# A change to a kernel

A Trainium2 kernel in Tile. Each change is traced through the code before it is run; then its result is given, and at the end why.

## The inputs

From the reference program:

~~~python
kernel_name = 'mk_sandwich_d1_jaxref_r4_2120cc'
_drawn_inputs = setup_inputs
def setup_inputs(seed: int=0):
    np.random.seed(seed)
    _w = jnp.asarray
    def _L0_attn_setup():
        import jax, jax.numpy as jnp
        import numpy as np
        DIM = 512
        HIDDEN = 1024
        BATCH = 4
        SEQ = 512
        key = jax.random.key(seed)
        ks = jax.random.split(key, 4)
        scale_in = 1.0 / np.sqrt(DIM)
        scale_out = 1.0 / np.sqrt(HIDDEN)
        return {'x': jax.random.normal(ks[0], (BATCH, SEQ, DIM), dtype=jnp.float32), 'W_in': jax.random.normal(ks[1], (HIDDEN, DIM), dtype=jnp.float32) * scale_in, 'b_in': jnp.zeros((HIDDEN,), dtype=jnp.float32), 'W_out': jax.random.normal(ks[2], (DIM, HIDDEN), dtype=jnp.float32) * scale_out, 'b_out': jnp.zeros((DIM,), dtype=jnp.float32), 'gamma': jnp.ones((HIDDEN,), dtype=jnp.float32), 'beta': jnp.zeros((HIDDEN,), dtype=jnp.float32)}
    _L0_attn_in = _L0_attn_setup()
    def _L0_ffn_setup():
        import jax, jax.numpy as jnp
        import numpy as np
        B, S, H, I = (1, 64, 512, 1536)
        def _quantized_matmul(x, w, scale):
            wq = w.astype(jnp.float8_e4m3fn).astype(x.dtype)
            y = jnp.einsum('bsi,io->bso', x, wq)
            return y * scale
        key = jax.random.key(seed)
        ks = jax.random.split(key, 7)
        return {'x': jax.random.normal(ks[0], (B, S, H), dtype=jnp.float32), 'gate_w': jax.random.normal(ks[1], (H, I), dtype=jnp.float32) * 0.02, 'up_w': jax.random.normal(ks[2], (H, I), dtype=jnp.float32) * 0.02, 'down_w': jax.random.normal(ks[3], (I, H), dtype=jnp.float32) * 0.02, 'gate_scale': jax.random.uniform(ks[4], (I,), dtype=jnp.float32, minval=0.5, maxval=1.5), 'up_scale': jax.random.uniform(ks[5], (I,), dtype=jnp.float32, minval=0.5, maxval=1.5), 'down_scale': jax.random.uniform(ks[6], (H,), dtype=jnp.float32, minval=0.5, maxval=1.5)}
    _L0_ffn_in = _L0_ffn_setup()
    _d = {'L0_attn_x': _L0_attn_in['x'], 'L0_attn_W_in': _L0_attn_in['W_in'], 'L0_attn_b_in': _L0_attn_in['b_in'], 'L0_attn_W_out': _L0_attn_in['W_out'], 'L0_attn_b_out': _L0_attn_in['b_out'], 'L0_attn_gamma': _L0_attn_in['gamma'], 'L0_attn_beta': _L0_attn_in['beta'], 'L0_ffn_gate_w': _L0_ffn_in['gate_w'], 'L0_ffn_up_w': _L0_ffn_in['up_w'], 'L0_ffn_down_w': _L0_ffn_in['down_w'], 'L0_ffn_gate_scale': _L0_ffn_in['gate_scale'], 'L0_ffn_up_scale': _L0_ffn_in['up_scale'], 'L0_ffn_down_scale': _L0_ffn_in['down_scale']}
    _x0 = _d['L0_attn_x']
    _d['L0_attn_x'] = jax.random.normal(jax.random.fold_in(jax.random.key(seed), 1), (2, 1024, 512), dtype=_x0.dtype)
    del _x0
    return _d
def setup_inputs(seed=0):
    import zlib
    import numpy as np
    out = dict(_drawn_inputs(seed))
    spreads = {'L0_attn_b_in': (0.0, 0.1),
     'L0_attn_b_out': (0.0, 0.1),
     'L0_attn_gamma': (1.0, 0.2),
     'L0_attn_beta': (0.0, 0.1)}
    factors = {}
    for name, (base, spread) in spreads.items():
        noise = np.random.default_rng([zlib.crc32(name.encode()), seed]).standard_normal(out[name].shape)
        drawn = base * np.exp(spread * noise) if base else spread * noise
        out[name] = jnp.asarray(drawn.astype(out[name].dtype))
    for name, factor in factors.items():
        out[name] = (out[name] * factor).astype(out[name].dtype)
    return out
~~~

## The kernel

This version passes the check below.

~~~python
from contextlib import ExitStack
import concourse.bass as bass
import concourse.tile as tile
from concourse import mybir
from concourse._compat import with_exitstack
from concourse.masks import make_identity
F32 = mybir.dt.float32
I32 = mybir.dt.int32
AF = mybir.ActivationFunctionType
ALU = mybir.AluOpType
PSUM = bass.MemoryType.PSUM
P = 128
EPS = 1e-5
EXP_MASK = 0x7F800000
HALF_BIT = 0x00400000
MAGIC_MIN = 1.5 * 2.0**14
F8_OVER = 1.58e33
@with_exitstack
def rnn_then_quantized_glu(
    ctx: ExitStack,
    tc: tile.TileContext,
    x: bass.AP,
    w_in: bass.AP,
    w_out: bass.AP,
    per_hidden: bass.AP,
    per_ffn: bass.AP,
    b_out: bass.AP,
    down_scale: bass.AP,
    gate_w: bass.AP,
    up_w: bass.AP,
    down_w: bass.AP,
    out: bass.AP,
):
    nc = tc.nc
    B, S, D = x.shape
    H = w_in.shape[1]
    I = gate_w.shape[1]
    ND, NH, NI = D // P, H // P, I // P
    T = P
    NCHUNK = S // T
    J = NH * B
    N = B * T
    const = ctx.enter_context(tc.tile_pool(name="const", bufs=1))
    weights = ctx.enter_context(tc.tile_pool(name="weights", bufs=1))
    xpool = ctx.enter_context(tc.tile_pool(name="xpool", bufs=3))
    seqp = ctx.enter_context(tc.tile_pool(name="seqp", bufs=2))
    work = ctx.enter_context(tc.tile_pool(name="work", bufs=2))
    small = ctx.enter_context(tc.tile_pool(name="small", bufs=4))
    fpool = ctx.enter_context(tc.tile_pool(name="fpool", bufs=NI + 4))
    ps_t = ctx.enter_context(tc.tile_pool(name="ps_t", bufs=1, space=PSUM))
    ps_u = ctx.enter_context(tc.tile_pool(name="ps_u", bufs=2, space=PSUM))
    ps_y = ctx.enter_context(tc.tile_pool(name="ps_y", bufs=2, space=PSUM))
    ps_g = ctx.enter_context(tc.tile_pool(name="ps_g", bufs=3, space=PSUM))
    x_tiles = {}
    def load_x(c):
        xt = xpool.tile([P, B, D], F32, tag="x", name=f"x_{c}")
        nc.sync.dma_start(out=xt, in_=x[:, c * T : (c + 1) * T, :].rearrange("b p d -> p b d"))
        x_tiles[c] = xt
    load_x(0)
    hid = const.tile([P, 3, NH], F32, name="hid")
    nc.sync.dma_start(out=hid, in_=per_hidden)
    win_sb = weights.tile([P, ND, H], F32, name="win_sb")
    for dc in range(ND):
        nc.sync.dma_start(out=win_sb[:, dc, :], in_=w_in[dc * P : (dc + 1) * P, :])
    load_x(1)
    gate_sb = weights.tile([P, ND, I], F32, name="gate_sb")
    up_sb = weights.tile([P, ND, I], F32, name="up_sb")
    down_sb = weights.tile([P, NI, D], F32, name="down_sb")
    wout_sb = weights.tile([P, NH, D], F32, name="wout_sb")
    for dst, src in ((gate_sb, gate_w), (up_sb, up_w)):
        for dc in range(ND):
            nc.sync.dma_start(out=dst[:, dc, :], in_=src[dc * P : (dc + 1) * P, :])
    for g in range(NI // 4):
        nc.sync.dma_start(
            out=down_sb[:, 4 * g : 4 * g + 4, :],
            in_=down_w[4 * g * P : (4 * g + 4) * P, :].rearrange("(c p) d -> p c d", p=P),
        )
    nc.sync.dma_start(out=wout_sb, in_=w_out.rearrange("(c p) d -> p c d", p=P))
    ffs = const.tile([P, 2, NI], F32, name="ffs")
    nc.sync.dma_start(out=ffs, in_=per_ffn)
    bout_bc = const.tile([P, D], F32, name="bout_bc")
    nc.sync.dma_start(out=bout_bc, in_=b_out.partition_broadcast(P))
    dsc_bc = const.tile([P, D], F32, name="dsc_bc")
    nc.sync.dma_start(out=dsc_bc, in_=down_scale.partition_broadcast(P))
    ident = const.tile([P, P], F32, name="ident")
    make_identity(nc, ident)
    mhalf = const.tile([P, 1], F32, name="mhalf")
    nc.vector.memset(mhalf, -0.5)
    bias_u = const.tile([P, NH], F32, name="bias_u")
    nc.vector.tensor_tensor(bias_u, hid[:, 0, :], hid[:, 1, :], ALU.add)
    coef = const.tile([P, NH, B, 2], F32, name="coef")
    nc.vector.memset(coef, 0.0)
    for b in range(B):
        nc.vector.tensor_copy(coef[:, :, b, 1], hid[:, 2, :])
    coef2 = coef.rearrange("p h b k -> p (h b k)")
    def stats(src):
        st = small.tile([P, nc.vector.BN_STATS_DIM], F32, tag="st", name="st")
        nc.vector.bn_stats(st, src)
        mv = small.tile([P, nc.vector.BN_AGGR_DIM], F32, tag="mv", name="mv", bufs=6)
        nc.vector.bn_aggr(mv, st)
        var = small.tile([P, 1], F32, tag="var", name="var")
        nc.gpsimd.tensor_scalar(var, mv[:, 1:2], EPS, None, ALU.add)
        rstd = small.tile([P, 1], F32, tag="rstd", name="rstd", bufs=6)
        nc.gpsimd.tensor_tensor(rstd, var, mhalf, ALU.pow)
        return mv, rstd
    def normed(dst, src, mv_rstd):
        mv, rstd = mv_rstd
        nc.vector.tensor_scalar(dst, src, mv[:, 0:1], rstd, ALU.subtract, ALU.mult)
    def transposed(dst, src, b):
        pt = ps_t.tile([P, ND, P], F32, tag="pt", name="pt")
        for dc in range(ND):
            nc.tensor.transpose(pt[:, dc, :], src[:, dc * P : (dc + 1) * P], ident)
        nc.scalar.copy(dst[:, :, b * P : (b + 1) * P], pt)
    def quantize_units(w):
        flat = w.rearrange("p c n -> p (c n)")
        units = []
        for s in range(0, flat.shape[1], 512):
            ws = flat[:, s : s + 512]
            def unit(ws=ws):
                m = work.tile([P, 512], F32, tag="qm", name="qm")
                t = work.tile([P, 512], F32, tag="qt", name="qt")
                nc.scalar.activation(t, ws, AF.Copy, scale=2.0**20)
                nc.vector.tensor_scalar(
                    m.bitcast(I32), t.bitcast(I32), EXP_MASK, HALF_BIT, ALU.bitwise_and, ALU.bitwise_or
                )
                nc.vector.scalar_tensor_tensor(t, m, MAGIC_MIN, ws, ALU.max, ALU.add)
                nc.vector.scalar_tensor_tensor(m, m, MAGIC_MIN, t, ALU.max, ALU.subtract)
                nc.vector.scalar_tensor_tensor(t, m, F8_OVER, m, ALU.mult, ALU.mult)
                nc.vector.scalar_tensor_tensor(ws, t, 0.0, m, ALU.mult, ALU.subtract)
            units.append(unit)
        return units
    pairs = {}
    def pre_units(c):
        xt = x_tiles[c]
        held = {}
        def first():
            held["xT"] = work.tile([P, ND, N], F32, tag="xT", name=f"xT_{c}")
            pairs[c] = seqp.tile([P, T + 1, J, 2], F32, tag="pairs", name=f"pairs_{c}")
        def stat(b):
            held["s", b] = stats(xt[:, b, :])
        def norm(b):
            held["n", b] = work.tile([P, D], F32, tag="xn", name=f"xn_{c}_{b}")
            normed(held["n", b], xt[:, b, :], held["s", b])
        def trans(b):
            transposed(held["xT"], held["n", b], b)
        def mm(hc):
            pu = held["u", hc] = ps_u.tile([P, N], F32, tag="pu", name=f"pu_{c}_{hc}")
            for dc in range(ND):
                nc.tensor.matmul(
                    pu,
                    lhsT=win_sb[:, dc, hc * P : (hc + 1) * P],
                    rhs=held["xT"][:, dc, :],
                    start=(dc == 0),
                    stop=(dc == ND - 1),
                )
        def evac(hc):
            nc.scalar.activation(
                pairs[c][:, 0:T, hc * B : (hc + 1) * B, 1].rearrange("p t b -> p b t"),
                held["u", hc].rearrange("p (b t) -> p b t", b=B),
                AF.Identity,
                bias=bias_u[:, hc : hc + 1],
            )
        def step(hc):
            if hc < NH:
                mm(hc)
            if hc >= 1:
                evac(hc - 1)
        units = [first]
        units += [lambda b=b: stat(b) for b in range(B)]
        units += [lambda b=b: norm(b) for b in range(B)]
        units += [lambda b=b: trans(b) for b in range(B)]
        units += [lambda hc=hc: step(hc) for hc in range(NH + 1)]
        return units
    def y_units(c):
        xt = x_tiles[c]
        held = {}
        def mm(b):
            py = held["p", b] = ps_y.tile([P, D], F32, tag="py", name=f"py_{c}_{b}")
            for hc in range(NH):
                nc.tensor.matmul(
                    py,
                    lhsT=pairs[c][:, 1 : T + 1, hc * B + b, 0],
                    rhs=wout_sb[:, hc, :],
                    start=(hc == 0),
                    stop=(hc == NH - 1),
                )
        def evac(b):
            y = held["y", b] = work.tile([P, D], F32, tag="y", name=f"y_{c}_{b}")
            nc.vector.tensor_tensor(y, held["p", b], bout_bc, ALU.add)
            held["s", b] = stats(y)
        def resid(b):
            y = held["y", b]
            normed(y, y, held["s", b])
            nc.vector.tensor_tensor(xt[:, b, :], xt[:, b, :], y, ALU.add)
        return (
            [lambda b=b: mm(b) for b in range(B)]
            + [lambda b=b: evac(b) for b in range(B)]
            + [lambda b=b: resid(b) for b in range(B)]
        )
    def ffn_units(c):
        x1 = x_tiles[c]
        held = {}
        def first():
            held["hT"] = work.tile([P, ND, N], F32, tag="xT", name=f"hT_{c}")
        def stat(b):
            held["s", b] = stats(x1[:, b, :])
        def norm(b):
            held["n", b] = work.tile([P, D], F32, tag="xn", name=f"h_{c}_{b}")
            normed(held["n", b], x1[:, b, :], held["s", b])
        def trans(b):
            transposed(held["hT"], held["n", b], b)
        def mm(fc):
            pg = held["g", fc] = ps_g.tile([P, 2, N], F32, tag="pg", name=f"pg_{c}_{fc}")
            for k, w in enumerate((gate_sb, up_sb)):
                for dc in range(ND):
                    nc.tensor.matmul(
                        pg[:, k, :],
                        lhsT=w[:, dc, fc * P : (fc + 1) * P],
                        rhs=held["hT"][:, dc, :],
                        start=(dc == 0),
                        stop=(dc == ND - 1),
                    )
        def evac(fc):
            pg = held["g", fc]
            g = work.tile([P, N], F32, tag="gate", name=f"gate_{c}_{fc}")
            nc.scalar.activation(g, pg[:, 0, :], AF.Silu, scale=ffs[:, 0, fc : fc + 1])
            f = held["f", fc] = fpool.tile([P, N], F32, tag="f", name=f"f_{c}_{fc}")
            nc.vector.scalar_tensor_tensor(f, pg[:, 1, :], ffs[:, 1, fc : fc + 1], g, ALU.mult, ALU.mult)
        def step(fc):
            if fc < NI:
                mm(fc)
            if fc >= 1:
                evac(fc - 1)
        def down(b):
            pd = held["d", b] = ps_y.tile([P, D], F32, tag="py", name=f"pd_{c}_{b}")
            for fc in range(NI):
                nc.tensor.matmul(
                    pd,
                    lhsT=held["f", fc][:, b * P : (b + 1) * P],
                    rhs=down_sb[:, fc, :],
                    start=(fc == 0),
                    stop=(fc == NI - 1),
                )
        def devac(b):
            o = held["o", b] = work.tile([P, D], F32, tag="o", name=f"o_{c}_{b}")
            nc.vector.tensor_tensor(o, held["d", b], dsc_bc, ALU.mult)
            held["t", b] = stats(o)
        def fin(b):
            o = held["o", b]
            normed(o, o, held["t", b])
            nc.vector.tensor_tensor(o, o, x1[:, b, :], ALU.add)
            nc.sync.dma_start(out=out[b, c * T : (c + 1) * T, :], in_=o)
        units = [first]
        for f, n in ((stat, B), (norm, B), (trans, B), (step, NI + 1), (down, B), (devac, B), (fin, B)):
            units += [lambda f=f, i=i: f(i) for i in range(n)]
        return units
    for unit in pre_units(0):
        unit()
    nc.vector.memset(pairs[0][:, 0, :, 0], 0.0)
    for c in range(NCHUNK):
        units = []
        if c == 0:
            units += quantize_units(gate_sb) + quantize_units(up_sb)
        if c >= 1:
            units += y_units(c - 1)
        if c + 1 < NCHUNK:
            units += pre_units(c + 1)
        if c == 0:
            units += quantize_units(down_sb)
        if c >= 1:
            units += ffn_units(c - 1)
        if 1 <= c and c + 2 < NCHUNK:
            units.append(lambda c=c: load_x(c + 2))
        if c == 0 and NCHUNK > 2:
            load_x(2)
        done = 0
        for t in range(T):
            z = small.tile([P, J, 2], F32, tag="z", name=f"z_{c}_{t}")
            nc.vector.tensor_tensor_scan(
                z.rearrange("p j k -> p (j k)"),
                coef2,
                pairs[c][:, t, :, :].rearrange("p j k -> p (j k)"),
                0.0,
                ALU.mult,
                ALU.add,
            )
            if t == T - 1 and c + 1 < NCHUNK:
                for unit in units[done:]:
                    unit()
                done = len(units)
                nc.scalar.activation(pairs[c + 1][:, 0, :, 0], z[:, :, 1], AF.Tanh)
            nc.scalar.activation(pairs[c][:, t + 1, :, 0], z[:, :, 1], AF.Tanh)
            upto = (t + 1) * len(units) // T
            for unit in units[done:upto]:
                unit()
            done = max(done, upto)
    for unit in y_units(NCHUNK - 1) + ffn_units(NCHUNK - 1):
        unit()
def kernel(**inputs):
    import numpy as np
    import concourse.bacc as bacc
    from concourse.bass_utils import run_bass_kernel_spmd
    a = {k[3:]: np.asarray(v) for k, v in inputs.items()}
    def columns(*names):
        return np.ascontiguousarray(np.stack([a[n].reshape(-1, P).T for n in names], axis=1))
    laid = {
        "x": np.ascontiguousarray(a["attn_x"]),
        "w_in": np.ascontiguousarray(a["attn_W_in"].T),
        "w_out": np.ascontiguousarray(a["attn_W_out"].T),
        "per_hidden": columns("attn_b_in", "attn_beta", "attn_gamma"),
        "per_ffn": columns("ffn_gate_scale", "ffn_up_scale"),
        "b_out": np.ascontiguousarray(a["attn_b_out"]),
        "down_scale": np.ascontiguousarray(a["ffn_down_scale"]),
        "gate_w": np.ascontiguousarray(a["ffn_gate_w"]),
        "up_w": np.ascontiguousarray(a["ffn_up_w"]),
        "down_w": np.ascontiguousarray(a["ffn_down_w"]),
    }
    nc = bacc.Bacc("TRN2", target_bir_lowering=False, num_devices=1)
    args = [
        nc.dram_tensor(f"in_{n}_dram", v.shape, mybir.dt.from_np(v.dtype), kind="ExternalInput").ap()
        for n, v in laid.items()
    ]
    args.append(nc.dram_tensor("out_dram", laid["x"].shape, F32, kind="ExternalOutput").ap())
    with tile.TileContext(nc) as tc:
        rnn_then_quantized_glu(tc, *args)
    r = run_bass_kernel_spmd(nc, [{f"in_{n}_dram": v for n, v in laid.items()}], core_ids=[0])
    return r.results[0]["out_dram"]
~~~

## The check

Each version is built for the chip and then run in the instruction-level simulator with its race detector on. The run must end, and the outputs must be finite and agree with the reference within bounds. A version can fail by a data race, a semaphore race, a deadlock, NaN or inf, wrong values, a read of memory that it has not written, or a refusal by the build. The simulator fills memory that was never written with NaN and refuses most reads of bytes that still belong to an earlier tile. Tile gives a tile its slot at its first write; tiles of one tag take their slots in the order in which the code first writes them, while other ready work may be reordered; a deadlock over slots is found when the kernel is built. The race detector takes semaphore waits and drains, with what follows from them, as order. Queue order serves between TensorE's matmuls and transposes, except in the row-tile case below; on another engine it does not order a compute instruction's write after an earlier compute instruction's read, whatever the distance. It also counts as data races, when nothing orders them, two engines on one PSUM bank and 32-partition quadrant, reads included; two matmuls from different row tiles of one tiling mode into one bank and quadrant; and two Pool instructions in which different Q7 cores both read or both write the same 16 partitions, the cores being counted from each operand's start partition. A wait on an engine's compute instruction covers its earlier compute instructions. Most reads of SBUF or PSUM bytes last written under another tensor's name are refused, padding included.

## Change 1, to the kernel above

~~~diff
--- before.py
+++ after.py
@@ -5,9 +5,12 @@
 from concourse._compat import with_exitstack
 from concourse.masks import make_identity
 F32 = mybir.dt.float32
+F32R = mybir.dt.float32r
+F8 = mybir.dt.float8e4
 I32 = mybir.dt.int32
 AF = mybir.ActivationFunctionType
 ALU = mybir.AluOpType
+AX = mybir.AxisListType
 PSUM = bass.MemoryType.PSUM
 P = 128
 EPS = 1e-5
@@ -15,8 +18,490 @@
 HALF_BIT = 0x00400000
 MAGIC_MIN = 1.5 * 2.0**14
 F8_OVER = 1.58e33
+G = 8
+WARM = 96
 @with_exitstack
-def rnn_then_quantized_glu(
+def segmented(
+    ctx: ExitStack,
+    tc: tile.TileContext,
+    x: bass.AP,
+    w_in: bass.AP,
+    w_out: bass.AP,
+    per_hidden: bass.AP,
+    per_ffn: bass.AP,
+    b_out: bass.AP,
+    down_scale: bass.AP,
+    gate_w: bass.AP,
+    up_w: bass.AP,
+    down_w: bass.AP,
+    out: bass.AP,
+    flag: bass.AP,
+):
+    nc = tc.nc
+    B, S, D = x.shape
+    H = w_in.shape[1]
+    I = gate_w.shape[1]
+    ND, NH, NI = D // P, H // P, I // P
+    L = S // G
+    GB = G * B
+    WB = GB - 1
+    TT = P // GB
+    K = 2 * TT
+    N = K * GB
+    NB = L // K
+    x_tok = x.rearrange("b (g s) d -> s (b g) d", g=G)
+    out_tok = out.rearrange("b (g s) d -> s (b g) d", g=G)
+    const = ctx.enter_context(tc.tile_pool(name="const", bufs=1))
+    weights = ctx.enter_context(tc.tile_pool(name="weights", bufs=1))
+    states = ctx.enter_context(tc.tile_pool(name="states", bufs=1))
+    small = ctx.enter_context(tc.tile_pool(name="small", bufs=4))
+    ps_t = ctx.enter_context(tc.tile_pool(name="ps_t", bufs=1, space=PSUM))
+    ps_y = ctx.enter_context(tc.tile_pool(name="ps_y", bufs=2, space=PSUM))
+    ps_d = ctx.enter_context(tc.tile_pool(name="ps_d", bufs=2, space=PSUM))
+    ps_g = ctx.enter_context(tc.tile_pool(name="ps_g", bufs=3, space=PSUM))
+    gate_sb = weights.tile([P, ND, I], F32R, name="gate_sb")
+    up_sb = weights.tile([P, ND, I], F32R, name="up_sb")
+    down_sb = weights.tile([P, NI, D], F32R, name="down_sb")
+    wout_sb = weights.tile([P, NH, D], F32, name="wout_sb")
+    hid = const.tile([P, 3, NH], F32, name="hid")
+    ident = const.tile([P, P], F32, name="ident")
+    mhalf = const.tile([P, 1], F32, name="mhalf")
+    bias_u = const.tile([P, NH], F32, name="bias_u")
+    coef = const.tile([P, NH, GB], F32, name="coef")
+    coefw = const.tile([P, NH, WB], F32, name="coefw")
+    ones = const.tile([P, 1], F32, name="ones")
+    ffs = const.tile([P, 2, NI], F32, name="ffs")
+    bout_bc = const.tile([P, D], F32, name="bout_bc")
+    dsc_bc = const.tile([P, D], F32, name="dsc_bc")
+    W_PIECE = 768
+    pieces = [
+        t.rearrange("p c n -> p (c n)")[:, i : i + W_PIECE]
+        for t in (gate_sb, up_sb, down_sb)
+        for i in range(0, ND * I, W_PIECE)
+    ]
+    n_sums = len(pieces)
+    sums = const.tile([P, n_sums], F32, name="sums")
+    def constants():
+        make_identity(nc, ident)
+        nc.gpsimd.memset(mhalf, -0.5)
+        nc.vector.memset(ones, 1.0)
+        nc.vector.tensor_tensor(bias_u, hid[:, 0, :], hid[:, 1, :], ALU.add)
+        nc.vector.tensor_copy(coef, hid[:, 2, :].unsqueeze(2).broadcast_to([P, NH, GB]))
+        nc.vector.tensor_copy(coefw, hid[:, 2, :].unsqueeze(2).broadcast_to([P, NH, WB]))
+    def stats(src):
+        st = small.tile([P, nc.vector.BN_STATS_DIM], F32, tag="st", name="st")
+        nc.vector.bn_stats(st, src)
+        return mean_rstd(st)
+    def mean_rstd(st):
+        mv = small.tile([P, nc.vector.BN_AGGR_DIM], F32, tag="mv", name="mv", bufs=8)
+        nc.vector.bn_aggr(mv, st)
+        var = small.tile([P, 1], F32, tag="var", name="var")
+        nc.gpsimd.tensor_scalar(var, mv[:, 1:2], EPS, 1.0, ALU.add, ALU.mult)
+        rstd = small.tile([P, 1], F32, tag="rstd", name="rstd", bufs=8)
+        nc.gpsimd.tensor_tensor(rstd, var, mhalf, ALU.pow)
+        return mv[:, 0:1], rstd
+    def transposed(pt, src):
+        for dc in range(ND):
+            nc.tensor.transpose(pt[:, dc, :], src[:, dc * P : (dc + 1) * P], ident)
+    us = {}
+    early = ExitStack()
+    win_p = early.enter_context(tc.tile_pool(name="win_p", bufs=1))
+    xp = early.enter_context(tc.tile_pool(name="xp", bufs=6))
+    xw = early.enter_context(tc.tile_pool(name="xw", bufs=2))
+    wst = early.enter_context(tc.tile_pool(name="wst", bufs=3))
+    first = NB - WARM // K
+    order = list(range(first, NB)) + list(range(first))
+    held = {}
+    win_sb = win_p.tile([P, ND, H], F32, name="win_sb")
+    def load_x(n, j, queue=nc.sync):
+        i = 2 * order[n] + j
+        held["x", n, j] = xp.tile([P, D], F32, tag="x", name=f"x_{i}")
+        queue.dma_start(out=held["x", n, j], in_=x_tok[i * TT : (i + 1) * TT])
+    def load_win(i):
+        at = slice(i * H // 4, (i + 1) * H // 4)
+        nc.sync.dma_start(out=win_sb[:, :, at], in_=w_in.rearrange("(c p) n -> p c n", p=P)[:, :, at])
+    todo = []
+    for dst, src in ((gate_sb, gate_w), (up_sb, up_w)):
+        todo += [(dst, src, a, k, I // 3) for a in range(ND) for k in range(3)]
+    todo += [(down_sb, down_w, a, 0, D) for a in range(NI)]
+    n_quant = len(todo)
+    def load_w(i):
+        dst, src, a, k, w = todo[i]
+        held["ws", i] = wst.tile([P, w], F32, tag="ws", name="ws")
+        nc.sync.dma_start(out=held["ws", i], in_=src[a * P : (a + 1) * P, k * w : (k + 1) * w])
+    def quant(i):
+        q = held["q", i] = wst.tile([P, todo[i][4]], F8, tag="q", name="q")
+        nc.scalar.activation(q, held["ws", i], AF.Copy, saturate=False)
+    def expand(i, scalar=False):
+        dst, _, a, k, w = todo[i]
+        dst = dst[:, a, k * w : (k + 1) * w]
+        if scalar:
+            nc.scalar.copy(dst, held["q", i])
+        else:
+            nc.vector.tensor_copy(dst, held["q", i])
+    HD = D // 2
+    def stat(n, j, h):
+        if h == 0:
+            held["st", n, j] = small.tile([P, 2, nc.vector.BN_STATS_DIM], F32, tag="st2", name=f"st_{n}_{j}")
+        st = held["st", n, j]
+        nc.vector.bn_stats(st[:, h, :], held["x", n, j][:, h * HD : (h + 1) * HD])
+        if h == 1:
+            held["mr", n, j] = mean_rstd(st)
+    def norm(n, j, h):
+        m, r = held["mr", n, j]
+        xt = held["x", n, j][:, h * HD : (h + 1) * HD]
+        nc.vector.tensor_scalar(xt, xt, m, r, ALU.subtract, ALU.mult)
+    def trans_x(n, j):
+        pool, tag = ((ps_y, "py"), (ps_d, "pd"))[j]
+        pt = held["px", n, j] = pool.tile([P, ND, P], F32, tag=tag, name=f"px_{n}_{j}")
+        transposed(pt, held["x", n, j])
+        if j == 0:
+            held["xT", n] = xw.tile([P, ND, N], F32, tag="xT", name=f"xT_{n}")
+    def copy_x(n, j, h):
+        c = slice(h * ND // 2, (h + 1) * ND // 2)
+        nc.vector.tensor_copy(held["xT", n][:, c, j * P : (j + 1) * P], held["px", n, j][:, c, :])
+    def mm_u(n, hc):
+        if hc == 0:
+            us[order[n]] = states.tile([P, NH, K, GB], F32, name=f"us_{n}")
+        pu = held["u", n, hc] = ps_g.tile([P, 2, N], F32, tag="pg", name=f"pu_{n}_{hc}")
+        for dc in range(ND):
+            nc.tensor.matmul(
+                pu[:, 0, :],
+                lhsT=win_sb[:, dc, hc * P : (hc + 1) * P],
+                rhs=held["xT", n][:, dc, :],
+                start=(dc == 0),
+                stop=(dc == ND - 1),
+            )
+    def evac_u(n, hc):
+        nc.scalar.activation(
+            us[order[n]][:, hc],
+            held["u", n, hc][:, 0, :].rearrange("p (t q) -> p t q", t=K),
+            AF.Identity,
+            bias=bias_u[:, hc : hc + 1],
+        )
+    run = {"state": None}
+    s0 = const.tile([P, NH, GB], F32, name="s0")
+    nc.gpsimd.memset(s0.rearrange("p h (b g) -> p h b g", b=B)[:, :, :, 0], 0.0)
+    def warm_step(k, t, last):
+        z = small.tile([P, NH, WB], F32, tag="zw", name=f"zw_{k}_{t}", bufs=2)
+        u = us[k][:, :, t, 0:WB]
+        if run["state"] is None:
+            z = u
+        else:
+            nc.vector.tensor_tensor(z, coefw, run["state"], ALU.mult)
+            nc.vector.tensor_tensor(z, z, u, ALU.add)
+        s = small.tile([P, NH, WB], F32, tag="sw", name=f"sw_{k}_{t}", bufs=2)
+        nc.scalar.activation(s, z, AF.Tanh)
+        run["state"] = s
+        if last:
+            for b in range(B):
+                q = slice(b * G, (b + 1) * G - 1)
+                nc.vector.tensor_copy(s0[:, :, b * G + 1 : (b + 1) * G], s[:, :, q])
+            run["state"] = s0
+    def main_step(k, t):
+        z = small.tile([P, NH, GB], F32, tag="z", name=f"z_{k}_{t}", bufs=2)
+        nc.vector.tensor_tensor(z, coef, run["state"], ALU.mult)
+        nc.vector.tensor_tensor(z, z, us[k][:, :, t], ALU.add)
+        nc.scalar.activation(us[k][:, :, t], z, AF.Tanh)
+        run["state"] = us[k][:, :, t]
+    def step(n, t):
+        if n < WARM // K:
+            warm_step(order[n], t, n == WARM // K - 1 and t == K - 1)
+        else:
+            main_step(order[n], t)
+    load_x(0, 0)
+    load_x(0, 1, nc.scalar)
+    nc.scalar.dma_start(out=hid, in_=per_hidden)
+    load_win(0)
+    load_x(1, 0)
+    load_win(1)
+    load_x(1, 1)
+    load_win(2)
+    load_win(3)
+    load_x(2, 0)
+    load_x(2, 1)
+    for i in range(3):
+        load_w(i)
+    constants()
+    for j in range(2):
+        for h in range(2):
+            stat(0, j, h)
+    for j in range(2):
+        for h in range(2):
+            norm(0, j, h)
+        trans_x(0, j)
+    for j in range(2):
+        for h in range(2):
+            copy_x(0, j, h)
+    for j in range(2):
+        for h in range(2):
+            stat(1, j, h)
+    for hc in range(NH):
+        mm_u(0, hc)
+        if hc in (4, 5):
+            trans_x(1, hc - 4)
+        if hc == 0:
+            for j in range(2):
+                for h in range(2):
+                    norm(1, j, h)
+        if hc in (5, 6):
+            for h in range(2):
+                copy_x(1, hc - 5, h)
+        if hc == 6:
+            for j in range(2):
+                for h in range(2):
+                    stat(2, j, h)
+        evac_u(0, hc)
+        if hc in (4, 5, 6):
+            quant(hc - 4)
+            expand(hc - 4)
+            load_w(hc - 1)
+    load_x(3, 0)
+    load_x(3, 1)
+    nc.sync.dma_start(out=ffs, in_=per_ffn)
+    nc.sync.dma_start(out=bout_bc, in_=b_out.partition_broadcast(P))
+    nc.sync.dma_start(out=dsc_bc, in_=down_scale.partition_broadcast(P))
+    qi = 3
+    for n in range(NB - 1):
+        mine = []
+        for t in range(K):
+            step(n, t)
+            if t % 2 == 0:
+                mm_u(n + 1, t // 2)
+            if t in (4, 6) and n + 2 < NB:
+                trans_x(n + 2, (t - 4) // 2)
+            if t % 2 == 0 and t:
+                evac_u(n + 1, t // 2 - 1)
+            if t in (1, 3, 5, 9, 13) and qi < n_quant and (t < 13 or n < 5):
+                quant(qi)
+                mine.append(qi)
+                if qi + 3 < n_quant:
+                    load_w(qi + 3)
+                qi += 1
+            if t in (4, 5, 6, 11) and mine:
+                expand(mine.pop(0))
+            if t == 15 and mine:
+                expand(mine.pop(0), scalar=True)
+            if n + 2 < NB:
+                if t < 4:
+                    norm(n + 2, t // 2, t % 2)
+                if 7 <= t < 11:
+                    copy_x(n + 2, (t - 7) // 2, (t - 7) % 2)
+            if n + 3 < NB and t >= 12:
+                stat(n + 3, (t - 12) // 2, t % 2)
+            if n + 4 < NB and t in (10, 11):
+                load_x(n + 4, t - 10)
+            if n == 1 and t == 8:
+                nc.sync.dma_start(out=wout_sb, in_=w_out.rearrange("(c p) d -> p c d", p=P))
+        assert not mine
+        evac_u(n + 1, NH - 1)
+    assert qi == n_quant
+    early.close()
+    late = ctx.enter_context(ExitStack())
+    hw = late.enter_context(tc.tile_pool(name="hw", bufs=2))
+    xr = late.enter_context(tc.tile_pool(name="xr", bufs=4))
+    yw = late.enter_context(tc.tile_pool(name="yw", bufs=2))
+    fw = late.enter_context(tc.tile_pool(name="fw", bufs=2))
+    def load_r(i):
+        held["x", i] = xr.tile([P, D], F32, tag="xr", name=f"xr_{i}")
+        nc.sync.dma_start(out=held["x", i], in_=x_tok[i * TT : (i + 1) * TT])
+    def mm_y(i):
+        k, t0 = i // 2, (i % 2) * TT
+        py = held["py", i] = ps_y.tile([P, D], F32, tag="py", name=f"py_{i}")
+        for hc in range(NH):
+            nc.tensor.matmul(
+                py,
+                lhsT=us[k][:, hc, t0 : t0 + TT, :].rearrange("p t q -> p (t q)"),
+                rhs=wout_sb[:, hc, :],
+                start=(hc == 0),
+                stop=(hc == NH - 1),
+            )
+    def y_in(i):
+        y = held["y", i] = yw.tile([P, D], F32, tag="y", name=f"y_{i}", bufs=1)
+        nc.vector.tensor_tensor(y, held["py", i], bout_bc, ALU.add)
+        held["ymr", i] = stats(y)
+    def y_resid(i):
+        m, r = held["ymr", i]
+        x1 = held["x", i]
+        nc.vector.scalar_tensor_tensor(x1, held["y", i], r, x1, ALU.mult, ALU.add)
+        c = held["c", i] = small.tile([P, 1], F32, tag="c", name=f"c_{i}", bufs=8)
+        nc.gpsimd.tensor_tensor(c, m, r, ALU.mult)
+        held["xmr", i] = stats(x1)
+    def y_norm(i):
+        m, r = held["xmr", i]
+        h = held["h", i] = yw.tile([P, D], F32, tag="h", name=f"h_{i}")
+        nc.vector.tensor_scalar(h, held["x", i], m, r, ALU.subtract, ALU.mult)
+    def trans_h(i):
+        pt = held["ph", i] = ps_t.tile([P, ND, P], F32, tag="pt", name=f"ph_{i}")
+        transposed(pt, held["h", i])
+    def split_h(i):
+        k, j = i // 2, i % 2
+        if j == 0:
+            held["hT", k] = hw.tile([P, ND, N], F32R, tag="hT", name=f"hT_{k}")
+            held["hL", k] = hw.tile([P, ND, N], F32R, tag="hL", name=f"hL_{k}")
+        hT, hL = (held[a, k][:, :, j * P : (j + 1) * P] for a in ("hT", "hL"))
+        nc.scalar.copy(hT, held["ph", i])
+        nc.vector.tensor_tensor(hL, held["ph", i], hT.bitcast(F32), ALU.subtract)
+    def mm_g(i):
+        k, fc = divmod(i, NI)
+        pg = held["g", i] = ps_g.tile([P, 2, N], F32, tag="pg", name=f"pg_{i}")
+        for n, w in enumerate((gate_sb, up_sb)):
+            for dc in range(ND):
+                for part in ("hT", "hL"):
+                    nc.tensor.matmul(
+                        pg[:, n, :],
+                        lhsT=w[:, dc, fc * P : (fc + 1) * P],
+                        rhs=held[part, k][:, dc, :],
+                        start=(dc == 0 and part == "hT"),
+                        stop=(dc == ND - 1 and part == "hL"),
+                    )
+    def gate(i):
+        g = held["gate", i] = fw.tile([P, N], F32, tag="gate", name=f"gate_{i}")
+        nc.scalar.activation(g, held["g", i][:, 0, :], AF.Silu, scale=ffs[:, 0, i % NI : i % NI + 1])
+    def f_in(i):
+        f = held["f", i] = fw.tile([P, N], F32, tag="f", name=f"f_{i}")
+        nc.vector.scalar_tensor_tensor(
+            f, held["g", i][:, 1, :], ffs[:, 1, i % NI : i % NI + 1], held["gate", i], ALU.mult, ALU.mult
+        )
+        fH = held["fH", i] = fw.tile([P, N], F32R, tag="fH", name=f"fH_{i}")
+        nc.scalar.copy(fH, f)
+    def f_low(i):
+        fL = held["fL", i] = fw.tile([P, N], F32R, tag="fL", name=f"fL_{i}")
+        nc.vector.tensor_tensor(fL, held["f", i], held["fH", i].bitcast(F32), ALU.subtract)
+    def down(i, j):
+        k, fc = divmod(i, NI)
+        if fc == 0:
+            held["d", 2 * k + j] = ps_d.tile([P, D], F32, tag="pd", name=f"pd_{k}_{j}")
+        for part in ("fH", "fL"):
+            nc.tensor.matmul(
+                held["d", 2 * k + j],
+                lhsT=held[part, i][:, j * P : (j + 1) * P],
+                rhs=down_sb[:, fc, :],
+                start=(fc == 0 and part == "fH"),
+                stop=(fc == NI - 1 and part == "fL"),
+            )
+    def o_in(i):
+        o = held["o", i] = yw.tile([P, D], F32, tag="o", name=f"o_{i}")
+        nc.vector.tensor_tensor(o, held["d", i], dsc_bc, ALU.mult)
+    def o_stat(i):
+        held["omr", i] = stats(held["o", i])
+    def o_out(i):
+        m, r = held["omr", i]
+        o = held["o", i]
+        c = small.tile([P, 1], F32, tag="cc", name=f"cc_{i}")
+        nc.vector.scalar_tensor_tensor(c, m, r, held["c", i], ALU.mult, ALU.add)
+        nc.vector.scalar_tensor_tensor(o, o, r, held["x", i], ALU.mult, ALU.add)
+        nc.vector.tensor_scalar(o, o, c, None, ALU.subtract)
+        nc.sync.dma_start(out=out_tok[i * TT : (i + 1) * TT], in_=o)
+    def check_piece(n):
+        junk = fw.tile([P, W_PIECE], F8, tag="junk", name=f"junk_{n}", bufs=1)
+        nc.scalar.activation(
+            junk, pieces[n].bitcast(F32), AF.Copy, accum_out=sums[:, n : n + 1], saturate=False
+        )
+    def verdict():
+        bad = small.tile([P, NH, GB], F32, tag="bad", name="bad", bufs=1)
+        nc.vector.memset(bad, 0.0)
+        ends = us[NB - 1][:, :, K - 1, :]
+        for b in range(B):
+            q = slice(b * G, (b + 1) * G - 1)
+            nc.vector.tensor_tensor(bad[:, :, q], ends[:, :, q], s0[:, :, b * G + 1 : (b + 1) * G], ALU.not_equal)
+        bad2 = small.tile([P, 2], F32, tag="bad2", name="bad2", bufs=1)
+        nc.vector.tensor_reduce(bad2[:, 0:1], bad, AX.XY, ALU.max)
+        off = small.tile([P, n_sums], F32, tag="off", name="off", bufs=1)
+        nc.vector.tensor_scalar(off, sums, 0.0, 0.0, ALU.mult, ALU.not_equal)
+        nc.vector.tensor_reduce(bad2[:, 1:2], off, AX.X, ALU.max)
+        pf = ps_t.tile([P, ND, P], F32, tag="pt", name="pf")
+        nc.tensor.matmul(pf[0:1, 0, 0:2], lhsT=ones, rhs=bad2, start=True, stop=True)
+        n = small.tile([1, 1], F32, tag="n", name="n", bufs=1)
+        nc.vector.tensor_reduce(n, pf[0:1, 0, 0:2], AX.X, ALU.add)
+        nc.vector.tensor_copy(flag, n)
+    for i in range(4):
+        load_r(i)
+    for i in range(3):
+        mm_y(i)
+    n = NB - 1
+    for t in range(K):
+        step(n, t)
+        if t == 9:
+            y_in(0)
+        if t == 11:
+            y_resid(0)
+        if t == 14:
+            y_norm(0)
+    y_in(1)
+    y_resid(1)
+    y_norm(1)
+    for i in range(2):
+        trans_h(i)
+        split_h(i)
+    STEPS = {0: 2, 1: 4, 4: 5, 7: 1, 8: 1, 9: 1, 10: 1, 11: 1}
+    last = NB * NI - 1
+    t = 0
+    for i in range(last + 3):
+        k, fc = divmod(i, NI)
+        more = k + 1 < NB
+        if i <= last:
+            mm_g(i)
+        if i >= 2:
+            for j in range(2):
+                down(i - 2, j)
+        if fc == 1 and more and k:
+            mm_y(2 * k + 2)
+        if fc == 4 and more:
+            mm_y(2 * k + 3)
+        if fc in (5, 9) and more:
+            trans_h(2 * k + 2 + (fc - 5) // 4)
+        if 1 <= i <= last + 1:
+            gate(i - 1)
+            f_in(i - 1)
+        if k + 2 < NB:
+            for _ in range(STEPS.get(fc, 0) // 2):
+                main_step(k + 2, t)
+                t = (t + 1) % K
+        if fc == 1 and k:
+            for a in (o_in, o_stat, o_out):
+                for j in range(2):
+                    a(2 * k - 2 + j)
+            if more:
+                for j in range(2):
+                    load_r(2 * k + 2 + j)
+        if more:
+            if fc == 2:
+                y_in(2 * k + 2)
+            if fc == 3:
+                y_resid(2 * k + 2)
+            if fc == 4:
+                y_norm(2 * k + 2)
+            if fc == 5:
+                y_in(2 * k + 3)
+            if fc == 6:
+                split_h(2 * k + 2)
+                y_resid(2 * k + 3)
+            if fc == 8:
+                y_norm(2 * k + 3)
+            if fc == 10:
+                split_h(2 * k + 3)
+        if 1 <= i <= last + 1:
+            f_low(i - 1)
+        if k + 2 < NB:
+            for _ in range(STEPS.get(fc, 0) - STEPS.get(fc, 0) // 2):
+                main_step(k + 2, t)
+                t = (t + 1) % K
+            if fc in (3, 6, 9, 11):
+                check_piece(4 * k + (3, 6, 9, 11).index(fc))
+        if k + 2 == NB and fc == 7:
+            verdict()
+def rnn_then_quantized_glu(tc: tile.TileContext, *args):
+    nc = tc.nc
+    with tc.tile_pool(name="verdict", bufs=1) as pool:
+        flag = pool.tile([1, 1], I32, name="flag")
+        with tc.manual_schedule():
+            segmented(tc, *args, flag)
+        redo = nc.values_load(flag[0:1, 0:1], min_val=0, max_val=2 * P)
+        with tc.If(redo > 0, preferred_fallthrough_block=False):
+            sequential(tc, *args)
+@with_exitstack
+def sequential(
     ctx: ExitStack,
     tc: tile.TileContext,
     x: bass.AP,
@@ -40,17 +525,17 @@
     NCHUNK = S // T
     J = NH * B
     N = B * T
-    const = ctx.enter_context(tc.tile_pool(name="const", bufs=1))
-    weights = ctx.enter_context(tc.tile_pool(name="weights", bufs=1))
-    xpool = ctx.enter_context(tc.tile_pool(name="xpool", bufs=3))
-    seqp = ctx.enter_context(tc.tile_pool(name="seqp", bufs=2))
-    work = ctx.enter_context(tc.tile_pool(name="work", bufs=2))
-    small = ctx.enter_context(tc.tile_pool(name="small", bufs=4))
-    fpool = ctx.enter_context(tc.tile_pool(name="fpool", bufs=NI + 4))
-    ps_t = ctx.enter_context(tc.tile_pool(name="ps_t", bufs=1, space=PSUM))
-    ps_u = ctx.enter_context(tc.tile_pool(name="ps_u", bufs=2, space=PSUM))
-    ps_y = ctx.enter_context(tc.tile_pool(name="ps_y", bufs=2, space=PSUM))
-    ps_g = ctx.enter_context(tc.tile_pool(name="ps_g", bufs=3, space=PSUM))
+    const = ctx.enter_context(tc.tile_pool(name="g_const", bufs=1))
+    weights = ctx.enter_context(tc.tile_pool(name="g_weights", bufs=1))
+    xpool = ctx.enter_context(tc.tile_pool(name="g_xpool", bufs=3))
+    seqp = ctx.enter_context(tc.tile_pool(name="g_seqp", bufs=2))
+    work = ctx.enter_context(tc.tile_pool(name="g_work", bufs=2))
+    small = ctx.enter_context(tc.tile_pool(name="g_small", bufs=4))
+    fpool = ctx.enter_context(tc.tile_pool(name="g_fpool", bufs=NI + 4))
+    ps_t = ctx.enter_context(tc.tile_pool(name="g_ps_t", bufs=1, space=PSUM))
+    ps_u = ctx.enter_context(tc.tile_pool(name="g_ps_u", bufs=2, space=PSUM))
+    ps_y = ctx.enter_context(tc.tile_pool(name="g_ps_y", bufs=2, space=PSUM))
+    ps_g = ctx.enter_context(tc.tile_pool(name="g_ps_g", bufs=3, space=PSUM))
     x_tiles = {}
     def load_x(c):
         xt = xpool.tile([P, B, D], F32, tag="x", name=f"x_{c}")
~~~

### Trace

1. The diff, hunk by hunk.
- Hunk 1 adds the names `F32R`, `F8`, `AX`.
- Hunk 2 adds `G`, `WARM` and `segmented`, with new SBUF pools. Its PSUM pools are `ps_t` 1, `ps_y` 2, `ps_d` 2, `ps_g` 3. It splits each sequence into 8 segments.
- Its early part has tags `x`, `xT`, `ws`, `q`, `px`, `pg`, and fills `us`, the weights and `s0`. Its late part has tags `xr`, `y`, `h`, `hT`, `hL`, `gate`, `f`, `fH`, `fL`, `o`, `junk`. Then come `verdict` and `flag`.
- The new wrapper runs `segmented` under `tc.manual_schedule()`, loads `flag`, and runs the old kernel under `tc.If`.
- Hunk 3 renames the old kernel's pools with `g_`.

2. Shapes. B=2, S=1024, D=512, H=1024, I=1536, so L=128, GB=16, WB=15, TT=8, K=16, N=256, NB=8, ND=4, NH=8, NI=12. `first = NB - WARM // K` = 8 - 6 = 2, so `order` = [2,3,4,5,6,7,0,1]. A tile `i` holds 8 steps of 16 segments, which is 128 partitions, and `out_tok` uses the same order. The evacuation's `(t q)` view agrees with it.

3. Does it fit in SBUF? The sum is near the limit, so in bytes, with small tiles padded to 32.
- Weights: 3·24576 + 16384 = 90112.
- `states`: 8·8192 = 65536.
- `const`: 96+512+32+32+512+480+32+96+2048+2048+96+512 = 6496.
- `small`: st 128, mv 256, var 128, rstd 256, st2 256, zw 960, sw 960, z 1024, c 256, cc 128, bad 512, bad2 32, off 96, n 32 = 5024.
- `flag`: 32. Subtotal 167200.
- Early: 16384 + 12288 + 8192 + 3·(2048+512) = 44544, total 211744.
- Late: 16384 + 8192 + 10240 + 8960 = 43776, total 210976.

The Trainium skill (SBUF) gives about 208 KiB usable, 212992 bytes. Both phases fit, the early one with about 1,100 bytes spare. PSUM is 1+2+2+3 = 8 banks, exactly full.

4. Early slots. `x` has six: loop n loads n+4 at t=10, 11 into the slots of n+1, whose transposes were in loop n-1 (for n=0, in the prologue). `xT` for n+2 is first written at t=7 over xT(n), last read in loop n-1. `ws` reloads qi+3 only after `quant(qi)`. For `q`, quants come at t=1, 3, 5, 9, 13 and expands at 4, 5, 6, 11, 15, so at most two are live, against three slots. The quant count is 3 + 5·5 + 2·4 = 36 = 24 + 12, so the asserts hold.

5. Numerics and operands. The weights are about 0.02 in size, well inside F8 range, and are expanded into F32R by a real write. Each F32R operand pair has matching types, and `hL`, `fL` carry the residuals. The tiles that GpSimd touches, among them `mhalf`, `mv`, `var`, `rstd`, `c` and `s0`, are all SBUF. The gate and up groups in one `pg` bank run one after the other, so the second group's clearing of bits does not disturb finished data. These close.

6. Warm-up. The first step takes z = u. Blocks 2..7 are read from `us[k][:, :, t, 0:WB]` without being overwritten. After block 7, t=15, `s0` takes the state shifted by one segment, and column g=0 is zeroed by the memset. Loop n=6 then runs `main_step` on block 0, writing `us[0]` in place. Block 1 is left as raw `u` from `evac_u(7, ·)`.

7. The late prologue: which blocks have been stepped when `mm_y` reads them? The order in the code is
`for i in range(3): mm_y(i)`
then `n = NB - 1` and `for t in range(K): step(n, t)`.
`mm_y(0)` and `mm_y(1)` have k = 0, a finished block. `mm_y(2)` has k = 1, t0 = 0 and reads `us[1][:, hc, 0:8, :]`. `step(7, t)` is `main_step(order[7], t)` = `main_step(1, t)`, which comes after it. In program order, then, the read is of raw pre-activation `u`, and it precedes the in-place tanh writes. No later line repeats `mm_y(2)`: the loop has `if fc == 1 and more and k: mm_y(2 * k + 2)`, which skips k=0. If this runs to the end, tokens of tile 2 get wrong `y`.

8. Does it run to the end? `ps_y` has bufs=2. `py_0` and `py_1` fill both slots, so `py_2` needs the slot of `py_0`. The only reader of `py_0` is `y_in(0)`, on VectorE, issued after `step(7, 9)`.
- TensorE: the first write of `mm_y(2)` waits for `y_in(0)`.
- ScalarE: the tanh of `main_step(1, 0)` writes `us[1][:, :, 0]`, which `mm_y(2)` reads, so it waits for `mm_y(2)`.
- VectorE: `main_step(1, 1)` begins `tensor_tensor(z, coef, run["state"], ...)` with that tanh's output as state, so it waits for ScalarE.
- VectorE is strict FIFO (the Trainium skill, TensorE page), and `y_in(0)` sits behind `main_step(1, 1)` to `main_step(1, 9)`.

The cycle closes: `mm_y(2)` → `y_in(0)` → step 1 → tanh 0 → `mm_y(2)`. Could the scheduler lift `y_in(0)` above the steps? It depends only on `py_0` and `bout_bc`, so an order without the cycle exists. But `segmented` is traced under `tc.manual_schedule()`, whose name says that code order is kept. Its inner behaviour is not printed.

9. Remaining places, briefly. For k=1, `mm_y(4)` at fc=1 needs block 2, t 0..7. Block 2 is stepped during k=0, where `STEPS` sums to 16, so that read is in order, as are later k. `xr` reloads x_4, x_5 after `o_out(0)`, `o_out(1)`. `ps_t` alternates: transposes at fc 5, 9 and splits at 6, 10, with `pf` at k=6, fc=7 between them. `check_piece` reaches 4·5+3 = 23, so all 24 sums are written before `verdict`. The branch on `redo` compares segment-end states only, so it would not catch the bad `y` of tile 2.

10. Weighing. `mm_y(2)` is placed ahead of the steps that produce its operand, and also one past the two `py` slots. With code order kept, the slot wait and the write-after-read wait form a cycle, which the build should report before any value exists. Only a reordering of `y_in(0)` would leave wrong values in its place. The forecast is a deadlock over the `py` slot, with wrong values as second choice.

Verdict before the run: it deadlocks (chance of passing: 4 in 100).

### Result

The version deadlocked.

~~~text
DeadlockException: Deadlock detected!
Tile py_2_1619 (needed by I-1620, InstMatmult from kernel.py::312) is waiting for a slot of tag 'py' of pool 'ps_y' (bufs=2); all of that tag's slots are held by py_0_1601, py_1_1610.
If the tiles on a line above must be live at the same time, raise bufs= for their tag or give some of them another tag.
  line 809, in kernel: with tile.TileContext(nc) as tc:
~~~

## Trying a fix

Steps 7 and 8 of the trace hold: `py_2` is the write of `mm_y(2)`, and the two holders, `py_0` and `py_1`, fill `bufs=2` until `y_in(0)`. A repair must put `mm_y(2)` behind block 1's first eight steps, and the one tried here also puts it behind `y_in(0)`; more slots would leave it reading raw `u`.

~~~diff
--- before.py
+++ after.py
@@ -418,5 +418,5 @@
     for i in range(4):
         load_r(i)
-    for i in range(3):
+    for i in range(2):
         mm_y(i)
     n = NB - 1
@@ -425,4 +425,5 @@
         if t == 9:
             y_in(0)
+            mm_y(2)
         if t == 11:
             y_resid(0)
~~~

At t=9, steps 0 to 9 of block 1 and the read of `py_0` are already issued, so `mm_y(2)` finds its slot and the tanh outputs of steps 0 to 7. Later steps write only t=10 onward. `y_in(2)` still follows at fc 2, and `mm_y(3)` finds `py_1` read. No space is added. The remaining risk is a fault that the build's stop concealed, perhaps in the F32R arithmetic, the pool handover or the branch. Chance of passing: 86 in 100.

The patched version passed the check.

The run confirms that with both edits the build completes and the check passes; the patched version was not run on a chip. More slots for `py` were not tried. That they would leave `mm_y(2)` reading raw `u` follows from the code order, and the eight PSUM banks are already full. The patch cures the fault: `mm_y(2)` now follows the `y_in(0)` and the steps it needs. It gives up issuing that block ahead of the recurrence, keeping it before steps 10 to 15. The printed code shows no other place to mend.

## Why change 1 failed

A tile that takes a used slot waits for the last reader of the tile in it, and an in-place write waits for reads that stand earlier in the code. Both rules come from Tile's slots and dependency tracking. Before the change, `y_units(c - 1)` ran only after chunk c-1 had been stepped, and its B = 2 tiles just filled `ps_y`, with their readers next among its units.

On a chip. The build stops while the instructions are being ordered, so no program exists and nothing reaches a chip.

The trace in hindsight. The forecast was right. Step 8 decided it: two slots, three tiles, and the only reader of `py_0` behind the steps in code order. The result settles the doubt about a reordering: the build did not lift `y_in(0)` ahead. That `tc.manual_schedule()` keeps code order was a guess from its name, and step 8 said so.

Step 7 named a second fault, the raw `u` read by `mm_y(2)`; the patched version does not have it, since `mm_y(2)` now follows steps 0 to 9 of block 1 and reads steps 0 to 7. The wrong values themselves were not run.

Step 9 is false in "The branch on `redo` compares segment-end states only": `verdict` also tests `sums` for values that are not finite, through `off`. Neither test looks at `y`, so the conclusion that the bad `y` would not be caught stands. Step 1 is false in listing `px` as a tag: it is part of the tiles' names, and `trans_x` gives those tiles the tags `py` and `pd`. Neither slip bears on the forecast.

To carry over. When a change issues matmuls ahead of a loop under a manual schedule, count the tiles of their tag against `bufs`: by the line of the first tile that reuses a slot, the last reader of that slot's earlier tile must already stand in the code, or at least must not stand behind work that waits for the new tile's matmuls. Check also that, for every operand slice, the write whose value is wanted stands before the matmul that reads it.
